# A change to a kernel

A Trainium2 kernel in Tile. Each change is traced through the code before it is run; then its result is given, and at the end why.

## The inputs

From the reference program:

~~~python
kernel_name = 'mk_gnn_resnorm_d1_gnn_r8_b42399'
_drawn_inputs = setup_inputs
def setup_inputs(seed: int=0):
    np.random.seed(seed)
    _w = jnp.asarray
    def _rec_inputs():
        import jax
        import jax.numpy as jnp
        _gk = jax.random.key(seed)
        x = -0.000202 + 1 * jax.random.normal(jax.random.fold_in(_gk, 1), (12500, 128), jnp.float32)
        _s = jax.random.randint(jax.random.fold_in(_gk, 2), (200000,), 0, 12500, jnp.int32)
        _d = jax.random.randint(jax.random.fold_in(_gk, 3), (200000,), 0, 12500, jnp.int32)
        _loop = jnp.arange(12500, dtype=jnp.int32)
        src = jnp.concatenate([_s, _d, _loop])
        dst = jnp.concatenate([_d, _s, _loop])
        _o = jnp.argsort(dst, stable=True)
        src = src[_o]
        dst = dst[_o]
        return (x, src, dst)
    x, src, dst = _rec_inputs()
    def _L0_gnn_setup():
        import jax, jax.numpy as jnp
        import numpy as np
        N_NODES = 6250
        N_EDGES = 100000
        IN_FEAT = 128
        OUT_FEAT = 128
        key = jax.random.key(seed)
        ks = jax.random.split(key, 9)
        s = 1.0 / np.sqrt(IN_FEAT)
        return {'x': jax.random.normal(ks[0], (N_NODES, IN_FEAT), dtype=jnp.float32), 'src': jax.random.randint(ks[1], (N_EDGES,), 0, N_NODES), 'dst': jax.random.randint(ks[2], (N_EDGES,), 0, N_NODES), 'W1': jax.random.uniform(ks[3], (IN_FEAT, OUT_FEAT), jnp.float32, -s, s), 'b1': jax.random.uniform(ks[4], (OUT_FEAT,), jnp.float32, -s, s), 'W2': jax.random.uniform(ks[5], (OUT_FEAT, 1), jnp.float32, -s, s), 'b2': jax.random.uniform(ks[6], (1,), jnp.float32, -s, s), 'W4': jax.random.uniform(ks[7], (IN_FEAT, OUT_FEAT), jnp.float32, -s, s), 'b4': jax.random.uniform(ks[8], (OUT_FEAT,), jnp.float32, -s, s)}
    _L0_gnn_all = _L0_gnn_setup()
    _L0_gnn_in = {k: v for k, v in _L0_gnn_all.items() if k in ('W1', 'b1', 'W2', 'b2', 'W4', 'b4')}
    del _L0_gnn_all
    return {'x': x, 'src': src, 'dst': dst, 'L0_gnn_W1': _L0_gnn_in['W1'], 'L0_gnn_b1': _L0_gnn_in['b1'], 'L0_gnn_W2': _L0_gnn_in['W2'], 'L0_gnn_b2': _L0_gnn_in['b2'], 'L0_gnn_W4': _L0_gnn_in['W4'], 'L0_gnn_b4': _L0_gnn_in['b4']}
def setup_inputs(seed=0):
    import zlib
    import numpy as np
    out = dict(_drawn_inputs(seed))
    spreads = {}
    factors = {'L0_gnn_b1': 26.638}
    for name, (base, spread) in spreads.items():
        noise = np.random.default_rng([zlib.crc32(name.encode()), seed]).standard_normal(out[name].shape)
        drawn = base * np.exp(spread * noise) if base else spread * noise
        out[name] = jnp.asarray(drawn.astype(out[name].dtype))
    for name, factor in factors.items():
        out[name] = (out[name] * factor).astype(out[name].dtype)
    return out
~~~

## The kernel

This version passes the check below. Parts that the changes do not touch are left out, as marked.

~~~python
from contextlib import ExitStack, contextmanager
import concourse.bass as bass
import concourse.tile as tile
from concourse import mybir
from concourse.bass import IndirectOffsetOnAxis, ds
from concourse.masks import make_identity
# ... lines 7 to 12 stand in the diff
OP = mybir.AluOpType
AX = mybir.AxisListType
SP = mybir.EngineType.SP
P = 128
D = 128
K = 8
BE = K * P
SUB = 2
WB = 96
SW = 41
AW = 130
G = 4
TC = 8
TG = 7
NZ = 9
AHEAD = 4
# ... lines 29 to 40 stand in the diff
EPS = 1e-5
@with_exitstack
def gnn_resnorm(
    ctx: ExitStack,
# ... lines 45 to 55 left out
):
    nc = tc.nc
    N = x.shape[0]
    E = src.shape[0]
    E1 = PLAIN * BE
    NS = PLAIN - (E1 - E) // CE
    NF = PLAIN + (E - E1) // CE
# ... lines 63 to 73 left out
    const = ctx.enter_context(tc.tile_pool(name="const", bufs=1))
    dram = ctx.enter_context(tc.tile_pool(name="dram", bufs=1, space=bass.MemoryType.DRAM))
    z = dram.tile([N, 2 * D], F32, name="z")
    ep = ctx.enter_context(tc.tile_pool(name="edges", bufs=1))
    pp = ctx.enter_context(tc.tile_pool(name="placed", bufs=2))
    sets = [(s0, min(P, NS - s0), min(P, NF - s0)) for s0 in range(PLAIN, NS, P)]
# ... lines 80 to 82 left out
    def set_of(s):
        s0 = 0 if s < PLAIN else PLAIN + (s - PLAIN) // P * P
# ... lines 85 to 90 left out
    def load(i):
        s0, n, full = sets[i]
        es = ep.tile([P, CE], I32, name="es")
# ... lines 94 to 122 left out
    ident = const.tile([P, P], F32, name="ident")
# ... lines 124 to 129 left out
    b4_r, b1_r, w2_r = rows["b4_r"], rows["b1_r"], rows["w2_r"]
    b2_c = const.tile([P, 1], F32, name="b2_c")
    nc.sync.dma_start(b2_c, bass.AP(tensor=b2.tensor, offset=b2.offset, ap=[[0, P], [1, 1]]))
    nc.sync.dma_start(wts[:, 1, :], W4)
    src_g = load_first(src, FIRST, MORE)
    dst_g = load_first(dst, FIRST, MORE)
# ... lines 136 to 138 left out
                   allow_small_or_imprecise_dtypes=True)
    iota_p = const.tile([P, 1], F32, name="iota_p")
    nc.gpsimd.iota(iota_p, pattern=[[0, 1]], base=0, channel_multiplier=1,
                   allow_small_or_imprecise_dtypes=True)
# ... lines 143 to 149 stand in the diff
    nc.vector.memset(ones_r, 1.0)
    cps = ctx.enter_context(tc.tile_pool(name="ps_c", bufs=1, space=bass.MemoryType.PSUM))
    fix = cps.tile([P, 512], F32, name="fix")
# ... lines 153 to 168 stand in the diff
            nc.vector.tensor_scalar(c, iota_p, float(n), v, op0=OP.is_ge, op1=OP.mult)
            return c
        ge = [at_least(f"ge{i}", i * SW) for i in range(4)]
# ... lines 172 to 177 left out
        nc.vector.memset(to, 1.0)
        place_c = const.tile([P, 1], F32, name="place_c")
        nc.vector.tensor_add(place_c, ge[1], ge[2])
        nc.vector.tensor_scalar(place_c, place_c, -float(SW), None, op0=OP.mult)
# ... lines 182 to 210 left out
        at = behind[WB:, 3 * SW:3 * SW + 3]
        nc.vector.tensor_scalar(at, lag[WB:, 3 * SW:3 * SW + 3], float(WB - 3 * SW), 4.25,
                                op0=OP.is_equal, op1=OP.mult)
        nc.vector.tensor_scalar(at, at, -4.0, None, op0=OP.add)
        place_w = const.tile([P, 1], F32, name="place_w")
        nc.vector.tensor_scalar(place_w, iota_p, -float(P), None, op0=OP.add)
        node_c = const.tile([P, 1], F32, name="node_c")
        nc.vector.tensor_scalar(node_c, iota_p, float(HT), None, op0=OP.mult)
        nc.vector.tensor_scalar(nid, iota_row[:, :HT], node_c, None, op0=OP.add)
        pair = const.tile([P, P // SUB], BF16, name="pair")
        nc.vector.tensor_add(pair, ident[:, 0::2], ident[:, 1::2])
        turn = []
        for h in range(SUB):
# ... lines 224 to 241 stand in the diff
    def tiles(s):
        return K if s < NF else KT
    def rows_of(s):
        if s < NH:
            t = zbuf[s // 2].rearrange("p k d -> p (k d)")[:, (s % 2) * BE:(s % 2 + 1) * BE]
# ... lines 247 to 250 left out
    def gather(s):
        (src_i, _, _), i = set_of(s)
        for k in range(tiles(s)):
# ... lines 254 to 257 left out
            at = (s * K + k) * 4 * len(chunks) // (NH * K) - 6
            if s < NH and 0 <= at < len(table_steps):
                waits.append((table_steps[at], mybir.DependencyClass.Sync))
# ... lines 261 to 264 left out
            gathers.append(ins)
    base_b = const.tile([1, NK], I32, name="base_b")
    base_f = const.tile([1, NS], F32, name="base_f")
    first_c = const.tile([P, NS], F32, name="first_c")
    base_c = const.tile([P, NK, SUB], F32, name="base_c")
    base_cs = base_c.rearrange("p b h -> p (b h)")
# ... lines 271 to 277 stand in the diff
        nc.vector.tensor_scalar(base_b[:, b0:b1_], base_r[:, c0:c1:SUB], float(N - WB), None,
                                op0=OP.min)
        nc.vector.tensor_copy(base_f[:, c0:c1], base_r[:, c0:c1])
        pb = ps.tile([P, G, P], F32, name="pw").rearrange("p g d -> p (g d)")[:, :c1 - c0]
        nc.tensor.matmul(pb, ones_r, base_f[:, c0:c1], start=True, stop=True)
        first = first_c[:, c0:c1]
        nc.vector.tensor_copy(first, pb)
        for h in range(SUB):
            nc.vector.tensor_scalar(base_c[:, b0:b1_, h], first[:, ::SUB],
                                    float(N - WB), None, op0=OP.min)
        nc.vector.tensor_scalar(first, first, float(N - SW), None, op0=OP.min)
        nc.vector.tensor_sub(far[:, c0:c1], first, base_cs[:, c0:c1])
        nc.vector.memset(far[WB:, c0:c1], 0.25)
# ... lines 291 to 311 left out
    def first_turned(t, ps):
# ... lines 313 to 315 left out
        pt = ps.tile([P, G, P], F32, name="pw")[:, 0, :n]
# ... lines 317 to 320 left out
    def place_first_dst(s0, m, ps, t):
        pt = first_turned(t, ps)
        def spread_k(t):
            t = t[:, s0:s0 + m].rearrange("p (o s) -> p o s", o=1)
            return t.to_broadcast([P, K, m])
        o = const.tile([P, K, FIRST], F32, name="f_o")[:, :, :m]
        nc.vector.tensor_tensor(o, pt, spread_k(first_c), op=OP.subtract)
        r = const.tile([P, K, FIRST], F32, name="f_r")[:, :, :m]
        nc.vector.tensor_tensor(r, pt, spread_k(base_cs), op=OP.subtract)
        for j, t in ((1, r), (2, o)):
            nc.scalar.activation(placed[0][j][:, :, s0:s0 + m], t, AF.Copy)
        check(r, WB)
        check(o, SW)
# ... lines 334 to 340 stand in the diff
        v.tensor_scalar(c[:, 0:1], d0, -float(BIG), float(NOT * BIG), op0=OP.mult, op1=OP.add)
        v.tensor_scalar(c[:, 1:2], d0, -float(N - SW), 0.0, op0=OP.add, op1=OP.max)
        v.tensor_scalar(c[:, 1:2], c[:, 1:2], -float(NOT), None, op0=OP.add)
        v.tensor_scalar(c[:, 2:3], bb, float(N - WB), float(NOT), op0=OP.min, op1=OP.add)
# ... lines 345 to 353 stand in the diff
                               op0=OP.add, op1=OP.add)
        yield
        t = ep.tile([P, CE], F32, name="et")[:n]
        nc.scalar.activation(t, ed[:, :CE], AF.Identity, scale=float(BIG), bias=c[:, 0:1])
        C = CE // 3
        for j in range(3):
# ... lines 360 to 366 stand in the diff
            nc.scalar.activation(step, step, AF.Square, accum_out=b[:, 4 + j:5 + j])
            nc.scalar.activation(q, q, AF.Square, accum_out=b[:, 7 + j:8 + j])
            yield
        v.tensor_add(b[:, 4:5], b[:, 4:5], b[:, 5:6])
        v.tensor_add(b[:, 4:5], b[:, 4:5], b[:, 6:7])
        v.tensor_sub(b[:, 4:5], b[:, 4:5], c[:, 3:4])
        v.memset(b[:, 5:7], 0.0)
# ... lines 374 to 423 stand in the diff
            v.tensor_tensor_scan(count, out_, most[:n].to_broadcast([n, C]),
# ... lines 425 to 461 stand in the diff
        f = ep.tile([P, CE], F32, name="es")[:n]
        low = w.bitcast(U16).rearrange("p (e h) -> p e h", h=2)[:, :BE, 0]
        nc.scalar.activation(f[:, :BE], low, AF.Copy)
        yield
        for e, to in ((f, src_i), (t, rel)):
            for k0 in range(0, K, G):
                pt = ps.tile([P, G, P], F32, name="pw")
                for j in range(G):
                    nc.tensor.transpose(pt[:, j, :n], e[:, (k0 + j) * P:(k0 + j + 1) * P],
                                        ident[:n, :n])
                nc.scalar.activation(to[:, k0:k0 + G, :n], pt[:, :, :n], AF.Copy)
# ... lines 473 to 480 stand in the diff
    ) as ps_l:
        parts, blocks = {}, {}
# ... lines 483 to 488 stand in the diff
            xt = zbuf[NX + 3 + h // 2].rearrange("p k d -> p (k d)")
            xt = xt[:, h % 2 * BE:(h % 2 + 1) * BE].rearrange("p (t d) -> p t d", d=D)
            nc.scalar.dma_start(
                xt[:np_, :m, :], x[n0:n0 + np_ * m, :].rearrange("(p t) d -> p t d", t=m))
            return xt
        def table_chunk(c, xt):
            n0, np_, m = chunks[c]
            zt = zbuf[NX + c % 3]
            py = ps_h.tile([P, K, D], F32, name="ph")
            for g0 in range(0, m, G):
                g = min(G, m - g0)
                px = ps_l.tile([P, G, P], F32, name="pd" if g0 else "pw")
# ... lines 501 to 507 stand in the diff
                                          start=True, stop=True)
                table_steps.append(pe)
            dve = nc.vector.tensor_copy(zt[:np_, :m, :D], py[:np_, :m, :])
            act = nc.scalar.activation(zt[:np_, :m, D:], xt[:np_, :m, :], AF.Copy)
# ... lines 512 to 515 left out
        def after(instructions):
            with ExitStack() as stack:
                for i in instructions:
                    stack.enter_context(tc.issue_after(i.ins))
                yield
        def load_block(b):
            base = nc.values_load(base_b[0:1, b:b + 1], engines=[SP], min_val=0, max_val=N - WB,
                                  skip_runtime_bounds_check_because="base_b is at most N - WB")
            xw = wp.tile([P, D], F32, name="xw", bufs=5)
            nc.sync.dma_start(xw[:WB], x[ds(base, WB), :])
            blocks[b] = {"base": base, "xw": xw}
            if b * SUB >= PLAIN:
                (_, _, rows_d), i = set_of(b * SUB)
                to_all = wp.tile([P, SUB, BE], BF16, name="to_all")
                nc.sync.dma_start(
# ... lines 531 to 543 stand in the diff
            nc.tensor.transpose(pw[:, :WB], d["xw"][:WB], ident[:WB, :WB])
            xwT = wp.tile([P, P], F32, name="xwT")
            nc.scalar.activation(xwT[:, :WB], pw[:, :WB], AF.Copy)
            pw = ps_l.tile([P, G, P], F32, name="pw")[:, :2, :]
            nc.tensor.matmul(pw[:WB], xwT[:, :WB], wts, start=True, stop=False)
            nc.tensor.matmul(pw[:WB, 1, :], ones_b[:, :WB], b4_3, start=False, stop=True)
            yu = yu_buf[b % len(yu_buf)]
            nc.scalar.activation(yu[:WB], pw[:WB], AF.Copy)
            d.update(u=yu[:, 1, :], yb=yu[:, 0, :])
            d["y3"] = part_y(b * SUB, SUB, d["yb"])
        def part_y(s, ns, yb):
            py = ps_l.tile([P, G, P], F32, name="pw")[:, :ns, :]
            for h in range(ns):
                pick = wp.tile([P, P], F32, name="pick")
# ... lines 558 to 569 left out
        def one_hot(s, half):
# ... lines 571 to 574 left out
            if s < PLAIN:
                (_, _, off), i = set_of(s)
                pd = ps_l.tile([P, G, P], F32, name="pd")
                pd = pd.rearrange("p k e -> p (k e)").bitcast(BF16)
                pd = pd.rearrange("p (k e) -> p k e", e=P)[:, :G, :]
# ... lines 580 to 585 left out
            elif half == 0:
                n = tiles(s)
                b, h = divmod(s, SUB)
                at = blocks[b]["to_all"].rearrange("p h (k e) -> p h k e", e=P)
                gap = oh[:3 * SW, :n, :]
                nc.scalar.activation(gap, at[:3 * SW, h, :n, :], AF.Abs, bias=away[:3 * SW])
                nc.scalar.activation(gap, gap, AF.Relu, scale=-1.0, bias=1.0)
        def spread_y(s):
            d = parts[s]
            b, h = divmod(s, SUB)
            d["ph"] = ps_h.tile([P, K, D], F32, name="ph")
            for k in range(tiles(s) if s >= NH else 0):
                nc.tensor.matmul(d["ph"][:, k, :], d["oh"][:, k, :], blocks[b]["y3"][h],
                                 start=True, stop=True)
# ... lines 600 to 606 stand in the diff
        def both(s):
            d = parts[s]
            b, h = divmod(s, SUB)
            for k0 in range(0, K, G):
# ... lines 611 to 617 stand in the diff
                    nc.tensor.matmul(ph, d["oh"][:, k0 + j, :], blocks[b]["y3"][h],
                                     start=True, stop=False)
                    nc.tensor.matmul(ph, xT[:, j, :], wneg, start=False, stop=True)
        def weights(s):
            n = tiles(s)
# ... lines 623 to 629 stand in the diff
                nc.vector.scalar_tensor_tensor(
                    h, d["ph"], 0.0, w2_f.to_broadcast([P, K, D]), op0=OP.max, op1=OP.mult)
            else:
                ph = d["ph"][:, :n, :]
                nc.vector.tensor_sub(ph, ph, zs[:, :n, :D])
                nc.vector.scalar_tensor_tensor(
# ... lines 636 to 683 stand in the diff
            b, h = divmod(s, SUB)
            bd = blocks[b]
# ... lines 686 to 694 stand in the diff
                                        None, op0=OP.is_equal)
                terms.append((sh[:WB, :WB], carry[0][:WB]))
            for i, (one, w) in enumerate(terms):
                nc.tensor.matmul(pa, one, w, start=h == 0 and i == 0,
                                 stop=h == 1 and i == len(terms) - 1)
            if h:
                total(b)
        def total(b):
            d = blocks[b]
            pa = d["pa"][:WB]
            a = wp.tile([P, AW], F32, name="a")
            nc.scalar.activation(a[:WB], pa, AF.Copy)
# ... lines 707 to 711 left out
        def normalize(b):
            d = blocks.pop(b)
            nc.vector.tensor_sub(own[:WB], own[:WB], d["a"][:WB, :D])
            if not batch:
                batch.append((wp.tile([P, LB, D], F32, name="v"),
                              wp.tile([P, LB, 2], F32, name="mv"), []))
            v, mv, of = batch[0]
# ... lines 719 to 726 left out
            if len(of) == LB or left < 3:
                m = len(of)
                sd = wp.tile([P, LB], F32, name="sd")
                nc.scalar.activation(sd[:WB, :m], mv[:WB, :m, 1], AF.Sqrt, bias=eps_c[:WB])
                nc.vector.reciprocal(sd[:WB, :m], sd[:WB, :m])
                ready.extend((base, v[:WB, j, :], mv[:WB, j, 0:1], sd[:WB, j:j + 1])
                             for j, base in enumerate(of))
                batch.clear()
            for _ in range(min(1 if left >= 12 else 3, len(ready))):
                base, vb, mean, rstd = ready.pop(0)
                o = wp.tile([P, D], F32, name="o", bufs=3)
                nc.vector.tensor_scalar(o[:WB], vb, mean, rstd, op0=OP.subtract, op1=OP.mult)
                nc.sync.dma_start(out[ds(base, WB), :], o[:WB])
            assert left or not ready
        def fetch(b):
            if b < NK:
# ... lines 743 to 748 stand in the diff
            done.append(table_chunk(c, xts[c]))
        first = place_first_src(0, FIRST, ps_l, src_f)
        gathered = [0]
# ... lines 752 to 762 left out
        with after(done[1]):
            place_first_dst(0, FIRST, ps_l, dst_f)
            place_c, m12, m2, yu_buf, behind, ones_b, b4_3, hot_c = constants()
            place_w = hot_c[0]
# ... lines 767 to 775 left out
        with after(done[7]):
            bases(FIRST, NS, ps_l)
            check_bases()
            place_first_src(FIRST, MORE, ps_l, src_g)
            place_first_dst(FIRST, MORE, ps_l, dst_g)
        turns = {s0 - P + AHEAD: i for i, (s0, _, _) in enumerate(sets) if i}
        edges = {}
        with after(done[9]):
            window(0)
            for s in (0, 1):
                one_hot(s, 0)
# ... lines 787 to 804 stand in the diff
                fetch(b + 2)
                if b + 1 < NK:
                    window(b + 1)
            if s + AHEAD < NS:
                gather(s + AHEAD)
            if s >= NH and s + 2 < NS:
# ... lines 811 to 820 stand in the diff
                if s == NS - 1:
                    weighted.append(weigh(s))
            if s % SUB == 0 and b > 1:
                with after(weighted if s == NS else []):
                    normalize(b - 2)
            if s % SUB and b + 1 in hot_blocks:
# ... lines 827 to 829 left out
            if s + 2 < NS and tiles(s + 2) > G:
                one_hot(s + 2, 1)
            if s % SUB == 0 and b + 1 in hot_blocks:
# ... lines 833 to 843 stand in the diff
            normalize(NK - 1)
    bad_i = const.tile([P, 1], I32, name="bad_i")
    with tc.tile_pool(name="post_ps", bufs=1, space=bass.MemoryType.PSUM) as pps:
        one = const.tile([P, 1], F32, name="one")
        nc.vector.tensor_reduce(one, bad, AX.X, OP.max)
        pb = pps.tile([P, P], F32, name="pb2")
        nc.tensor.transpose(pb, one.to_broadcast([P, P]), ident)
        nc.vector.tensor_reduce(one, pb, AX.X, OP.max)
        nc.vector.tensor_scalar(bad_i, one, 0.0, None, op0=OP.is_gt)
    flag = nc.values_load(bad_i[0:1, 0:1], min_val=0, max_val=1)
    with tc.If(flag > 0):
        any_dst(tc, x, out, src, dst, wneg, wts, b1, W2, b2_c, b4, b4_r, ident, iota_row, iota_p, eps_c)
def any_dst(tc, x, out, src, dst, wneg, wts, b1, W2, b2_c, b4, b4_r, ident, iota_row, iota_p, eps_c):
    nc = tc.nc
    N = x.shape[0]
    E = src.shape[0]
    NT = -(-N // P)
    NF = N // P
    NR = (NT + 1) * P
    groups = [(t, min(TG, NF - t), P) for t in range(0, NF, TG)]
    if N % P:
        groups.append((NF, 1, N % P))
    with tc.tile_pool(name="g_dram", bufs=1, space=bass.MemoryType.DRAM) as dram:
        z = dram.tile([NR, 2 * D], F32, name="z")
        acc = dram.tile([NR, AW], F32, name="acc")
        with tc.tile_pool(name="g_pre", bufs=1) as ep:
# ... lines 870 to 879 left out
        with tc.tile_pool(name="g_tab", bufs=2) as tp, tc.tile_pool(
            name="g_tab_ps", bufs=2, space=bass.MemoryType.PSUM
        ) as tps:
            for t0, nt, n in groups:
                xs = tp.tile([P, TG, D], F32, name="gx")
# ... lines 885 to 890 left out
                for j in range(nt):
                    px = tps.tile([P, P], F32, name="gpx")
                    nc.tensor.transpose(px[:, :n], xs[:n, j, :], ident[:n, :n])
                    xT = tp.tile([P, P], F32, name="gxT")
# ... lines 895 to 899 left out
        with tc.tile_pool(name="gen1", bufs=1) as g1, tc.tile_pool(
            name="gen", bufs=2
        ) as gp, tc.tile_pool(name="gen_ps", bufs=2, space=bass.MemoryType.PSUM) as gps:
# ... lines 903 to 907 left out
            w2_r = g1.tile([P, D], F32, name="w2_r")
# ... lines 909 to 911 left out
            def block(e0, n_k, n_p):
# ... lines 913 to 921 left out
                for k, n in enumerate([n_p] * n_k):
# ... lines 923 to 931 left out
                    hs = gp.tile([P, D], F32, name="ghs")
                    lg = gp.tile([P, 1], F32, name="glg")
# ... lines 934 to 940 left out
                    pd = gps.tile([P, P], F32, name="gpd")
# ... lines 942 to 952 left out
                    nc.vector.scalar_tensor_tensor(
                        e[:n, :n], same[:n, :n], 1.0, lower[:n, :n], op0=OP.mult, op1=OP.mult,
                        accum_out=c[:n, 0:1])
# ... lines 956 to 958 left out
                    to = gp.tile([P, 1], I32, name="gto")
# ... lines 960 to 963 left out
            whole = E // BE * BE
# ... lines 965 to 970 left out
        with tc.tile_pool(name="g_fin", bufs=2) as fp, tc.tile_pool(
            name="g_fin_ps", bufs=2, space=bass.MemoryType.PSUM
        ) as fps:
            for t0, nt, n in groups:
                for j in range(nt):
# ... lines 976 to 978 left out
                    xs = fp.tile([P, D], F32, name="fx")
                    nc.sync.dma_start(xs[:n], x[r0:r0 + n, :])
                    px = fps.tile([P, P], F32, name="fpx")
                    nc.tensor.transpose(px[:, :n], xs[:n], ident[:n, :n])
                    xT = fp.tile([P, P], F32, name="fxT")
# ... lines 984 to 1007 left out
def kernel(**inputs):
# ... lines 1009 to 1013 left out
    for name in _INS:
        a = _np.ascontiguousarray(inputs[name])
        arrays[f"in_{name}_dram"] = a
        args.append(nc.dram_tensor(f"in_{name}_dram", a.shape, mybir.dt.from_np(a.dtype), kind="ExternalInput").ap())
    shape = tuple(inputs['x'].shape)
    args.append(nc.dram_tensor("out_0_dram", shape, F32, kind="ExternalOutput").ap())
# ... lines 1020 to 1023 left out
~~~

## The check

Each version is built for the chip and then run in the instruction-level simulator with its race detector on. The run must end, and the outputs must be finite and agree with the reference within bounds. A version can fail by a data race, a semaphore race, a deadlock, NaN or inf, wrong values, a read of memory that it has not written, or a refusal by the build. The simulator fills memory that was never written with NaN and refuses most reads of bytes that still belong to an earlier tile. Tile gives a tile its slot at its first write; tiles of one tag take their slots in the order in which the code first writes them, while other ready work may be reordered; a deadlock over slots is found when the kernel is built.

## Change 1, to the kernel above

~~~diff
--- before.py
+++ after.py
@@ -7,6 +7,7 @@
 from concourse._compat import with_exitstack
 F32 = mybir.dt.float32
 BF16 = mybir.dt.bfloat16
+F16 = mybir.dt.float16
 I32 = mybir.dt.int32
 U16 = mybir.dt.uint16
 AF = mybir.ActivationFunctionType
@@ -29,12 +30,14 @@
 LB = 6
 NH = 8
 FIRST = P // K
-MORE = 2
+MORE = 4
 PLAIN = FIRST + MORE
 HS = 64
+HR = 2
+HB = 8
 HT = 9
 HOT = P * HT
-CE = 1116
+CE = 1182
 PM = 31
 BIG = 1 << 16
 NOT = P
@@ -143,7 +146,8 @@
     lag = const.tile([P, P], F32, name="lag")
     nc.gpsimd.iota(lag, pattern=[[-1, P]], base=0, channel_multiplier=1,
                    allow_small_or_imprecise_dtypes=True)
-    wneg = const.tile([P, D], F32, name="wneg")
+    wni = const.tile([P, 2, D], F32, name="wni")
+    wneg = wni[:, 0, :]
     eps_c = const.tile([P, 1], F32, name="eps_c")
     nc.vector.memset(eps_c, EPS)
     ones_r = const.tile([1, P], F32, name="ones_r")
@@ -153,16 +157,17 @@
     iota_f = fix[:, :WB].rearrange("p (o m) -> p o m", o=1)
     own = fix[:, WB:WB + D]
     nid = fix[:, WB + D:WB + D + HT]
-    bits = fix[:, WB + D + HT:WB + D + HT + 186 + 64].bitcast(I32)
-    gate = fix[:, 512 - 3 * K:].rearrange("p (i k) -> p i k", k=K)
+    bits = fix[:, WB + D + HT:512 - 2 * K].bitcast(I32)
+    gate = fix[:, 512 - 2 * K:].rearrange("p (i k) -> p i k", k=K)
     w2_f = w2_r.rearrange("p (o m) -> p o m", o=1)
     YB = WB + 3
     oh_buf = [const.tile([P, K, P], BF16, name=f"oh{i}") for i in range(2)]
-    to = const.tile([P, P], F32, name="to")
+    to = const.tile([P, HR, P], F32, name="to")
     away = const.tile([P, 1], F32, name="away")
     def constants():
         nc.vector.tensor_copy(ident_b, ident)
         nc.vector.tensor_scalar_mul(wneg, wts[:, 0, :], -1.0)
+        nc.vector.tensor_copy(wni[:, 1, :], ident)
         nc.scalar.activation(fix[:, :WB], iota_row[:, :WB], AF.Copy)
         def at_least(name, n, v=1.0):
             c = const.tile([P, 1], F32, name=name)
@@ -224,18 +229,25 @@
             turn.append(const.tile([P, 1], F32, name=f"turn{h}"))
             nc.vector.tensor_reduce(turn[h], ident[:, h::2], AX.X, OP.add)
         most = const.tile([P, 1], F32, name="most")
-        nc.vector.memset(most, float(SW + HS))
+        nc.vector.memset(most, float(SW + HR * HS))
         apart = const.tile([P, PM], F32, name="apart")
         nc.vector.tensor_scalar(apart, iota_row[:, :PM], 2048.0, None, op0=OP.mult)
+        aparts = [apart]
+        for r in range(1, HR):
+            a = const.tile([P, PM], F32, name=f"apart{r}")
+            nc.vector.tensor_scalar(a, apart, -float(r * HOT), None, op0=OP.add)
+            aparts.append(a)
         return (place_c, m12, m2, yu_buf, behind, ones_b, b4_3,
-                (place_w, pair, turn, apart, most))
-    wx_buf = [const.tile([P, K, AW], F32, name=f"wx{i}") for i in range(3)]
+                (place_w, pair, turn, aparts, most))
+    wx_buf = [const.tile([P, K, AW], F32, name=f"wx{i}") for i in range(2)]
     for t in wx_buf:
         nc.vector.memset(t[:, :, D + 1:], 1.0)
-    wxh_buf = [const.tile([P, AW], F32, name=f"wxh{i}") for i in range(3)]
+    wxh_buf = [const.tile([P, HR, AW], F32, name=f"wxh{i}") for i in range(2)]
     for t in wxh_buf:
-        nc.vector.memset(t[:, D + 1:], 1.0)
-    hot_t = const.tile([P, HT, 2 * D], F32, name="hot_t")
+        nc.vector.memset(t[:, :, D + 1:], 1.0)
+    tabs = const.tile([P, HR, HT, 3, D], BF16, name="tabs")
+    xT_buf = [const.tile([P, G, P], F32, name=f"xT{i}") for i in range(HR)]
+    of_buf = const.tile([P, 2, HT // 3, HB * HS], BF16, name="of")
     hots = {}
     zbuf = [const.tile([P, K, 2 * D], F32, name=f"zbuf{i}") for i in range(NZ)]
     NX = NH // 2
@@ -271,7 +283,7 @@
     far = const.tile([P, NS], F32, name="far")
     step_c = const.tile([P, NK], F32, name="step_c")
     nc.vector.memset(step_c[:, 0:1], 0.0)
-    bad = const.tile([P, 12 + 13 * len(sets)], F32, name="bad")
+    bad = const.tile([P, 12 + 14 * len(sets)], F32, name="bad")
     nc.vector.memset(bad, 0.0)
     def bases(c0, c1, ps):
         b0, b1_ = c0 // SUB, c1 // SUB
@@ -334,7 +346,7 @@
     def place(i, ps, es, ed, bb):
         s0, n, full = sets[i]
         es, ed, bb = es[:n], ed[:n], bb[:n]
-        pair, turn, apart, most = hot_c[1:]
+        pair, turn, aparts, most = hot_c[1:]
         v = nc.vector
         c = ep.tile([P, 6], F32, name="col")[:n]
         d0, nxt = ed[:, 0:1], ed[:, CE:]
@@ -345,9 +357,9 @@
         v.tensor_sub(c[:, 2:3], d0, c[:, 2:3])
         v.tensor_sub(c[:, 3:4], nxt, d0)
         v.tensor_scalar(c[:, 5:6], c[:, 2:3], -float(P), None, op0=OP.add)
-        b = bad[:n, 12 + 13 * i:25 + 13 * i]
+        b = bad[:n, 12 + 14 * i:26 + 14 * i]
         v.tensor_scalar(b[:, 0:1], c[:, 3:4], -float(SW - 1), None, op0=OP.add)
-        v.tensor_scalar(b[:full, 1:2], c[:full, 3:4], -1.0, float(CE - BE - HS),
+        v.tensor_scalar(b[:full, 1:2], c[:full, 3:4], -1.0, float(CE - BE - HR * HS),
                         op0=OP.mult, op1=OP.add)
         v.tensor_scalar(b[:, 2:3], c[:, 2:3], -1.0, -float(NOT), op0=OP.mult, op1=OP.add)
         v.scalar_tensor_tensor(b[:full, 3:4], c[:full, 2:3], float(NOT - WB + 1), c[:full, 3:4],
@@ -360,7 +372,7 @@
             at = slice(j * C, (j + 1) * C)
             step = ps.tile([P, G, P], F32, name="pw").rearrange("p g d -> p (g d)")[:n, :C]
             v.tensor_sub(step, ed[:, j * C + 1:(j + 1) * C + 1], ed[:, at])
-            q = ep.tile([P, C], F32, name="eq")[:n]
+            q = ep.tile([P, P * G], F32, name="eq")[:n, :C]
             v.tensor_sub(q, es[:, at], ed[:, at])
             v.tensor_mul(q, q, step)
             v.scalar_tensor_tensor(t[:, at], step, 0.0, t[:, at], op0=OP.is_equal, op1=OP.mult)
@@ -374,50 +386,64 @@
         v.tensor_add(t, t, es)
         yield
         key = ep.tile([P, CE + 1], F32, name="ed")[:n, :CE]
-        v.tensor_tensor(
-            key.rearrange("p (a m) -> p a m", m=PM), t.rearrange("p (a m) -> p a m", m=PM),
-            apart[:n].rearrange("p (o m) -> p o m", o=1).to_broadcast([n, CE // PM, PM]), op=OP.add)
-        yield
-        v.scalar_tensor_tensor(key, es, float(HOT), key, op0=OP.is_lt, op1=OP.mult)
-        yield
-        top = ep.tile([P, HS], F32, name="top")[:n]
-        for j in range(0, HS, 8):
-            v.max(top[:, j:j + 8], key)
+        hi = ep.tile([P, HR, HS], F16, name="hi")[:n]
+        hd = ep.tile([P, HR, HS], BF16, name="hd")[:n]
+        hrel = pp.tile([P, HR, P // SUB], F32, name="hrel")
+        nb = -(-n // SUB)
+        for r in range(HR):
+            apart = aparts[r][:n]
+            whole = CE // PM * PM
+            v.tensor_tensor(
+                key[:, :whole].rearrange("p (a m) -> p a m", m=PM),
+                t[:, :whole].rearrange("p (a m) -> p a m", m=PM),
+                apart.rearrange("p (o m) -> p o m", o=1).to_broadcast([n, CE // PM, PM]), op=OP.add)
+            if whole < CE:
+                v.tensor_tensor(key[:, whole:], t[:, whole:], apart[:, :CE - whole], op=OP.add)
             yield
-            v.match_replace(key, top[:, j:j + 8], key, -1.0)
+            if r:
+                v.scalar_tensor_tensor(key, es, float(r * HOT), key, op0=OP.is_ge, op1=OP.mult)
+                yield
+            v.scalar_tensor_tensor(key, es, float((r + 1) * HOT), key, op0=OP.is_lt, op1=OP.mult)
             yield
-        v.tensor_scalar(b[:full, 12:13], top[:full, HS - 1:], -1.0, float(NOT * BIG),
-                        op0=OP.mult, op1=OP.add)
-        hs = ep.tile([P, CE // 3], I32, name="eq")[:n, :4 * HS].rearrange("p (a m) -> p a m", m=HS)
-        ti = hs[:, 3, :]
-        v.tensor_copy(ti, top)
-        v.tensor_scalar(hs[:, 0, :], ti, 2047, None, op0=OP.bitwise_and)
-        v.tensor_scalar(hs[:, 1, :], ti, BIG.bit_length() - 1, None, op0=OP.logical_shift_right)
-        hd = ep.tile([P, 2, HS], F32, name="hd")[:n]
-        v.tensor_copy(hd[:, 0, :], hs[:, 0, :])
-        v.tensor_scalar(hd[:, 1, :], hs[:, 1, :], c[:, 5:6], None, op0=OP.add)
-        hot_d = dram.tile([P, 2, HS], F32, name=f"hot_d{i}")
-        nc.sync.dma_start(hot_d[:n, :, :], hd)
-        hr = ep.tile([P, SUB * HS], BF16, name="hr")[:n]
-        for h in range(SUB):
-            v.tensor_scalar(hr[:, h * HS:(h + 1) * HS], hd[:, 1, :], turn[h][:n], None, op0=OP.mult)
-        nb = -(-n // SUB)
-        pt = ps.tile([P, G, P], F32, name="pw")[:, 0, :nb]
-        nc.tensor.matmul(pt, hr, pair[:n, :nb], start=True, stop=True)
-        hrel = pp.tile([P, P // SUB], F32, name="hrel")
-        nc.scalar.activation(hrel[:, :nb], pt, AF.Copy, bias=float(P))
-        hots[s0] = hot_d, hrel
-        yield
+            top = ep.tile([P, HS], F32, name="top")[:n]
+            for j in range(0, HS, 8):
+                v.max(top[:, j:j + 8], key)
+                yield
+                v.match_replace(key, top[:, j:j + 8], key, -1.0)
+                yield
+            v.scalar_tensor_tensor(t, key, 0.0, t, op0=OP.is_ge, op1=OP.mult)
+            v.tensor_scalar(b[:full, 12 + r:13 + r], top[:full, HS - 1:], -1.0, float(NOT * BIG),
+                            op0=OP.mult, op1=OP.add)
+            hs = ep.tile([P, P * G], I32, name="eq")[:n, :4 * HS]
+            hs = hs.rearrange("p (a m) -> p a m", m=HS)
+            ti = hs[:, 3, :]
+            v.tensor_copy(ti, top)
+            v.tensor_scalar(hs[:, 0, :], ti, 2047, None, op0=OP.bitwise_and)
+            v.tensor_scalar(hs[:, 1, :], ti, BIG.bit_length() - 1, None, op0=OP.logical_shift_right)
+            v.tensor_copy(hi[:, r, :], hs[:, 0, :])
+            v.tensor_scalar(hd[:, r, :], hs[:, 1, :], c[:, 5:6], None, op0=OP.add)
+            hr = ep.tile([P, SUB * HS], BF16, name="hr")[:n]
+            for h in range(SUB):
+                v.tensor_scalar(hr[:, h * HS:(h + 1) * HS], hd[:, r, :], turn[h][:n], None,
+                                op0=OP.mult)
+            pt = ps.tile([P, G, P], F32, name="pw")[:, 0, :nb]
+            nc.tensor.matmul(pt, hr, pair[:n, :nb], start=True, stop=True)
+            nc.scalar.activation(hrel[:, r, :nb], pt, AF.Copy, bias=float(P))
+            yield
+        hot_s = dram.tile([HR, P, HS], F16, name=f"hot_s{i}")
+        hot_r = dram.tile([P, HR, HS], BF16, name=f"hot_r{i}")
+        nc.sync.dma_start(hot_s[:, :n, :].rearrange("r p e -> p r e"), hi)
+        nc.sync.dma_start(hot_r[:n], hd)
+        hots[s0] = hot_s, hot_r, hrel, n
         w = ep.tile([P, CE], I32, name="ew")[:n]
         C = CE // 6
         for j in range(6):
             at = slice(j * C, (j + 1) * C)
             pw = ps.tile([P, G, P], F32, name="pw").rearrange("p g d -> p (g d)")[:n]
-            kept, count = pw[:, :C], pw[:, C:2 * C]
-            v.tensor_scalar(kept, t[:, at], float(NOT * BIG), None, op0=OP.is_ge)
-            q = ep.tile([P, 2 * C], F32, name="eq")[:n]
-            keep, out_ = q[:, :C], q[:, C:]
-            v.scalar_tensor_tensor(keep, key[:, at], 0.0, kept, op0=OP.is_ge, op1=OP.mult)
+            count = pw[:, :C]
+            q = ep.tile([P, P * G], F32, name="eq")[:n]
+            keep, out_ = q[:, :C], q[:, C:2 * C]
+            v.tensor_scalar(keep, t[:, at], float(NOT * BIG), None, op0=OP.is_ge)
             v.scalar_tensor_tensor(w[:, at], t[:, at], float((2 * NOT - 1) * BIG), keep,
                                    op0=OP.min, op1=OP.mult)
             v.tensor_scalar(out_, keep, -1.0, 1.0, op0=OP.mult, op1=OP.add)
@@ -425,37 +451,45 @@
                                  c[:, 4:5] if j else 0.0, op0=OP.add, op1=OP.min)
             v.tensor_copy(c[:, 4:5], count[:, C - 1:])
             move = out_.bitcast(I32)
-            v.scalar_tensor_tensor(move, count, float(BIG << 8), keep, op0=OP.mult, op1=OP.mult)
-            v.tensor_tensor(w[:, at], w[:, at], move, op=OP.bitwise_or)
+            v.scalar_tensor_tensor(move, count, -128.0, keep, op0=OP.add, op1=OP.mult)
+            v.scalar_tensor_tensor(w[:, at], move, 24, w[:, at], op0=OP.logical_shift_left,
+                                   op1=OP.bitwise_or)
             yield
         v.tensor_sub(b[:full, 10:11], c[:full, 4:5], c[:full, 3:4])
-        v.tensor_scalar(b[:full, 10:11], b[:full, 10:11], -float(HS), None, op0=OP.add)
+        v.tensor_scalar(b[:full, 10:11], b[:full, 10:11], -float(HR * HS), None, op0=OP.add)
         v.tensor_scalar(b[:full, 11:12], b[:full, 10:11], -1.0, None, op0=OP.mult)
-        C = CE // 6
-        for r in range((SW + HS).bit_length()):
+        R = (SW + HR * HS).bit_length()
+        assert R == 8
+        for r in range(R):
             u = ep.tile([P, CE], I32, name="ew" if r % 2 else "et")[:n]
             m = 1 << r
+            C = bits.shape[1] - m
             for c0 in range(0, CE, C):
                 c2 = min(c0 + C + m, CE)
                 c1 = c2 - m
                 bit = bits[:n, :c2 - c0]
-                v.tensor_scalar(bit, w[:, c0:c2], 7 - r, 31,
-                                op0=OP.logical_shift_left, op1=OP.arith_shift_right)
+                if r < R - 1:
+                    v.tensor_scalar(bit, w[:, c0:c2], 7 - r, 31,
+                                    op0=OP.logical_shift_left, op1=OP.arith_shift_right)
+                else:
+                    v.tensor_scalar(bit, w[:, c0:c2], 0, -1, op0=OP.is_gt, op1=OP.mult)
                 v.scalar_tensor_tensor(u[:, c0:c2], bit, -1, w[:, c0:c2],
                                        op0=OP.bitwise_xor, op1=OP.bitwise_and)
                 v.copy_predicated(u[:, c0:c1].bitcast(F32), bit[:, m:m + c1 - c0],
                                   w[:, c0 + m:c1 + m].bitcast(F32))
                 yield
+                if c2 == CE:
+                    break
             w = u
         to = ep.tile([P, CE + 1], I32, name="ed")[:n, :BE]
         v.tensor_scalar(to, w[:, :BE], BIG.bit_length() - 1, 2 * NOT - 1,
                         op0=OP.logical_shift_right, op1=OP.bitwise_and)
-        off = ep.tile([P, BE], BF16, name="off")
+        off = ep.tile([P, P * G], F32, name="eq").bitcast(BF16)
         nc.scalar.activation(off[:n], to, AF.Identity, bias=c[:, 1:2])
         rows_d = dram.tile([P, BE], BF16, name=f"off_d{i}")
         nc.sync.dma_start(rows_d[:n, :], off[:n])
         yield
-        t = ep.tile([P, CE], F32, name="ew")[:n]
+        t = ep.tile([P, CE], F32, name="et")[:n]
         nc.scalar.activation(t[:, :BE], to, AF.Identity, bias=c[:, 2:3])
         src_i = pp.tile([P, K, P], I32, name="src_i")
         rel = pp.tile([P, K, P], BF16, name="rel")
@@ -473,8 +507,6 @@
                 yield
         placed[s0] = src_i, rel, rows_d
     with tc.manual_schedule(engines={SP}), tc.tile_pool(name="work", bufs=2) as wp, tc.tile_pool(
-        name="tab", bufs=2
-    ) as tp, tc.tile_pool(
         name="ps_h", bufs=2, space=bass.MemoryType.PSUM
     ) as ps_h, tc.tile_pool(
         name="ps_l", bufs=1, space=bass.MemoryType.PSUM
@@ -483,6 +515,10 @@
         carry = [None]
         batch = []
         ready = []
+        xTs = []
+        def next_xT():
+            xTs.append(xT_buf[len(xTs) % len(xT_buf)])
+            return xTs[-1]
         def table_load(c):
             n0, np_, m = chunks[c]
             h = c % 4
@@ -501,7 +537,7 @@
                 for j in range(g):
                     pe = nc.tensor.transpose(px[:, j, :np_], xt[:np_, g0 + j, :], ident[:np_, :np_])
                 table_steps.append(pe)
-                xT = tp.tile([P, G, P], F32, name="txT")
+                xT = next_xT()
                 nc.scalar.activation(xT[:, :g, :np_], px[:, :g, :np_], AF.Copy)
                 for j in range(g):
                     pe = nc.tensor.matmul(py[:np_, g0 + j, :], xT[:, j, :np_], wts[:, 0, :],
@@ -531,13 +567,21 @@
                     to_all.rearrange("p h e -> p (h e)"),
                     rows_d[i:i + SUB, :].rearrange("(o h) e -> o (h e)", o=1).to_broadcast([P, SUB * BE]))
                 blocks[b]["to_all"] = to_all
-                (hot_d, _), j = hot_set(b)
-                hot_all = wp.tile([P, SUB, 2, HS], F32, name="hot_all")
+                (hot_s, hot_r, _, n), _ = hot_set(b)
+                hot_rel = wp.tile([P, SUB, HR, HS], BF16, name="hot_rel")
                 nc.sync.dma_start(
-                    hot_all.rearrange("p h a e -> p (h a e)"),
-                    hot_d[i:i + SUB, :, :].rearrange("(o h) a e -> o (h a e)", o=1).to_broadcast(
-                        [P, SUB * 2 * HS]))
-                blocks[b]["hot_all"] = hot_all
+                    hot_rel.rearrange("p h r e -> p (h r e)"),
+                    hot_r[i:i + SUB].rearrange("(o h) r e -> o (h r e)", o=1).to_broadcast(
+                        [P, SUB * HR * HS]))
+                blocks[b]["hot_rel"] = hot_rel
+                for r in range(HR):
+                    i0, m = hot_batch(r, i, n)
+                    if i == i0:
+                        t = hot_src[r] = wp.tile([P, HB * HS], F16, name=f"hot_src{r}", bufs=1)
+                        nc.sync.dma_start(
+                            t[:, :m * HS],
+                            hot_s[r, i:i + m, :].rearrange("(o p) e -> o (p e)", o=1).to_broadcast(
+                                [P, m * HS]))
         def window(b):
             d = blocks[b]
             pw = ps_l.tile([P, G, P], F32, name="pw")[:, 0, :]
@@ -600,7 +644,7 @@
         def one_hot_w(s):
             n = tiles(s)
             (_, rel, _), i = set_of(s)
-            ow = wp.tile([P, K, WB], F32, name="ow", bufs=3)[:, :n, :]
+            ow = wp.tile([P, K, WB], F32, name="ow", bufs=2)[:, :n, :]
             nc.vector.tensor_tensor(ow, iota_f.to_broadcast([P, n, WB]),
                                     rel[:, :n, i:i + 1].to_broadcast([P, n, WB]), op=OP.is_equal)
             parts[s]["ow"] = ow
@@ -611,7 +655,7 @@
                 px = ps_l.tile([P, G, P], F32, name="pw")
                 for j in range(G):
                     nc.tensor.transpose(px[:, j, :], rows_of(s)[:, k0 + j, :], ident)
-                xT = tp.tile([P, G, P], F32, name="txT")
+                xT = next_xT()
                 nc.scalar.activation(xT, px, AF.Copy)
                 for j in range(G):
                     ph = d["ph"][:, k0 + j, :]
@@ -623,7 +667,7 @@
             d = parts[s]
             zs = rows_of(s)
             xs = zs if s < NH else zs[:, :, D:]
-            wx = wx_buf[s % 3]
+            wx = wx_buf[s % 2]
             h = d["ph"]
             if s < NH:
                 both(s)
@@ -636,48 +680,89 @@
                     h[:, :n, :], ph, 0.0, w2_f.to_broadcast([P, n, D]), op0=OP.max, op1=OP.mult)
             lg = wp.tile([P, K], F32, name="lg")
             summed = nc.vector.tensor_reduce(lg[:, :n], h[:, :n, :], AX.X, OP.add)
-            nc.scalar.activation(gate[:, s % 3, :n], lg[:, :n], AF.Sigmoid, bias=b2_c)
+            nc.scalar.activation(gate[:, s % 2, :n], lg[:, :n], AF.Sigmoid, bias=b2_c)
             nc.scalar.activation(wx[:, :n, D], lg[:, :n], AF.Sigmoid, bias=b2_c)
             return summed
         def weigh(s):
             n = tiles(s)
             zs = rows_of(s)
             xs = zs if s < NH else zs[:, :, D:]
-            w = gate[:, s % 3, :n].rearrange("p (k e) -> p k e", e=1)
-            return nc.vector.tensor_tensor(wx_buf[s % 3][:, :n, :D], xs[:, :n, :],
+            w = gate[:, s % 2, :n].rearrange("p (k e) -> p k e", e=1)
+            return nc.vector.tensor_tensor(wx_buf[s % 2][:, :n, :D], xs[:, :n, :],
                                            w.to_broadcast([P, n, D]), op=OP.mult)
         def hot_set(b):
             s0 = PLAIN + (b * SUB - PLAIN) // P * P
             return hots[s0], (b * SUB - s0) // SUB
+        def hot_batch(r, i, n):
+            lead = r * HB // HR
+            i0 = (i + lead) // HB * HB - lead
+            return max(i0, 0), min(i0 + HB, n) - max(i0, 0)
+        def tables():
+            xs = of_buf.rearrange("p a t e -> p (a t e)").bitcast(F32)[:, :HT * D]
+            xs = xs.rearrange("p (t d) -> p t d", d=D)
+            for r in range(HR):
+                nc.sync.dma_start(
+                    xs, x[r * HOT:(r + 1) * HOT, :].rearrange("(p t) d -> p t d", t=HT))
+                for c in range(3):
+                    nc.scalar.activation(tabs[:, r, :, c, :], xs, AF.Copy)
+                    if c < 2:
+                        nc.vector.tensor_sub(xs, xs, tabs[:, r, :, c, :])
+        def hot_fetch(b, groups):
+            (_, _, _, n), j = hot_set(b)
+            for r in range(HR):
+                i0, m = hot_batch(r, j * SUB, n)
+                if i0 != j * SUB:
+                    continue
+                w = m * HS
+                for g in groups:
+                    if g == 0:
+                        hot_x[r] = ps_l.tile([P, G, P], F32, name="pd").rearrange("p g e -> p (g e)")
+                    of = of_buf[:, g % 2, :, :w]
+                    T = HT // 3
+                    nc.vector.tensor_tensor(
+                        of, hot_src[r][:, :w].rearrange("p (o e) -> p o e", o=1).to_broadcast([P, T, w]),
+                        nid[:, g * T:(g + 1) * T].rearrange("p (t e) -> p t e", e=1).to_broadcast(
+                            [P, T, w]), op=OP.is_equal)
+                    for t in range(T):
+                        for c in range(3):
+                            nc.tensor.matmul(
+                                hot_x[r][:, :w], tabs[:, r, g * T + t, c, :], of[:, t, :],
+                                start=g == 0 and t == 0 and c == 0,
+                                stop=g == 2 and t == T - 1 and c == 2)
+                    if g == 2:
+                        nc.scalar.activation(
+                            xT_buf[r].rearrange("p g e -> p (g e)")[:, :w], hot_x[r][:, :w], AF.Copy)
         def hot_one_hot(b):
-            d = blocks[b]
-            at = d["hot_all"].rearrange("p h (o a) e -> p o a h e", o=1)
-            d["of"] = wp.tile([P, HT, P], F32, name="of", bufs=1)
-            nc.vector.tensor_tensor(
-                d["of"].rearrange("p t (h e) -> p t h e", e=HS),
-                at[:, :, 0, :, :].to_broadcast([P, HT, SUB, HS]),
-                nid.rearrange("p (t o e) -> p t o e", o=1, e=1).to_broadcast([P, HT, SUB, HS]),
-                op=OP.is_equal)
-            nc.vector.tensor_scalar(to[:WB].rearrange("p (h e) -> p h e", e=HS), at[:WB, 0, 1, :, :],
+            at = blocks[b]["hot_rel"].rearrange("p h r e -> p r h e")
+            nc.vector.tensor_scalar(to[:WB].rearrange("p r (h e) -> p r h e", e=HS), at[:WB],
                                     place_w[:WB], None, op0=OP.is_equal)
         def hot_rows(b):
             d = blocks[b]
-            d["px"] = ps_l.tile([P, G, P], F32, name="pd")[:, :2, :]
-            for t in range(HT):
-                nc.tensor.matmul(d["px"], d["of"][:, t, :], hot_t[:, t, :], start=t == 0, stop=False)
-            nc.tensor.matmul(d["px"][:, 0, :], to[:YB], d["yb"][:YB], start=False, stop=True)
+            (_, _, _, n), j = hot_set(b)
+            px = ps_l.tile([P, G, P], F32, name="pd").rearrange("p (r a) e -> p r a e", a=2)
+            d["px"] = px
+            for r in range(HR):
+                i0, _ = hot_batch(r, j * SUB, n)
+                xT = xT_buf[r][:, (j * SUB - i0) // SUB, :]
+                nc.tensor.matmul(px[:, r], xT, wni, start=True, stop=False)
+                nc.tensor.matmul(px[:, r, 0, :], to[:YB, r, :], d["yb"][:YB], start=False, stop=True)
         def hot_weights(b):
-            (_, hrel), j = hot_set(b)
+            (_, _, hrel, _), j = hot_set(b)
             d = blocks[b]
             wx = d["wxh"] = wxh_buf[b % len(wxh_buf)]
-            h = wp.tile([P, D], F32, name="hh", bufs=1)
-            lg = wp.tile([P, 1], F32, name="lgh")
-            nc.vector.scalar_tensor_tensor(
-                h, d["px"][:, 0, :], 0.0, w2_r, op0=OP.max, op1=OP.mult, accum_out=lg)
-            nc.scalar.activation(wx[:, D:D + 1], lg, AF.Sigmoid, bias=b2_c)
-            nc.scalar.activation(wx[:, :D], d["px"][:, 1, :], AF.Copy, scale=wx[:, D:D + 1])
-            d["owh"] = wp.tile([P, WB], F32, name="owh", bufs=3)
-            nc.vector.tensor_scalar(d["owh"], fix[:, :WB], hrel[:, j:j + 1], None, op0=OP.is_equal)
+            lg = wp.tile([P, HR], F32, name="lgh")
+            for r in range(HR):
+                h = wp.tile([P, D], F32, name="hh", bufs=1)
+                nc.vector.scalar_tensor_tensor(
+                    h, d["px"][:, r, 0, :], 0.0, w2_r, op0=OP.max, op1=OP.mult,
+                    accum_out=lg[:, r:r + 1])
+            nc.scalar.activation(wx[:, :, D], lg, AF.Sigmoid, bias=b2_c)
+            for r in range(HR):
+                nc.scalar.activation(wx[:, r, :D], d["px"][:, r, 1, :], AF.Copy,
+                                     scale=wx[:, r, D:D + 1])
+            d["owh"] = wp.tile([P, HR, WB], F32, name="owh")
+            nc.vector.tensor_tensor(d["owh"], iota_f.to_broadcast([P, HR, WB]),
+                                    hrel[:, :, j:j + 1].to_broadcast([P, HR, WB]), op=OP.is_equal)
         def add_up(s):
             n = tiles(s)
             d = parts.pop(s)
@@ -686,9 +771,9 @@
             if h == 0:
                 bd["pa"] = ps_l.tile([P, AW], F32, name="pa")
             pa = bd["pa"][:WB]
-            terms = [(d["ow"][:, k, :], wx_buf[s % 3][:, k, :]) for k in range(n)]
+            terms = [(d["ow"][:, k, :], wx_buf[s % 2][:, k, :]) for k in range(n)]
             if h and b in hot_blocks:
-                terms.append((bd["owh"], bd["wxh"]))
+                terms.extend((bd["owh"][:, r, :], bd["wxh"][:, r, :]) for r in range(HR))
             if h and carry[0] is not None:
                 sh = wp.tile([P, P], F32, name="sh")
                 nc.vector.tensor_scalar(sh[:WB, :WB], lag[:WB, :WB], step_c[:WB, b:b + 1],
@@ -743,6 +828,7 @@
                 load_block(b)
         hot_blocks = range(PLAIN // SUB, NK)
         xts, done = [], []
+        hot_src, hot_x = {}, {}
         def chunk():
             c = len(done)
             xts.extend(table_load(i) for i in range(len(xts), min(c + 3, len(chunks))))
@@ -787,18 +873,16 @@
                 one_hot(s, 1)
                 if s == 0:
                     spread_y(0)
-        for s in range(NS + 2):
+        for s in range(NS + 1):
             if s in turns:
                 edges[s + 3] = turns[s], load(turns[s])
             if s in edges:
                 i, loaded = edges.pop(s)
                 steps = place(i, ps_l, *loaded)
             if s == NH:
-                nc.sync.dma_start(
-                    hot_t, z[:HOT, :].rearrange("(p t) d -> p t d", t=HT))
-                nc.scalar.activation(hot_t[:, :, :D], hot_t[:, :, :D], AF.Copy, scale=-1.0)
+                tables()
             if s % 2 == 0 or s < PLAIN - 3:
-                for _ in range(4 if s < PLAIN - 4 else 1):
+                for _ in range(5 if s < PLAIN - 4 else 1):
                     next(steps, None)
             b = s // SUB
             if s % SUB == 0:
@@ -811,10 +895,8 @@
                 one_hot(s + 2, 0)
             if s + 1 < NS:
                 spread_y(s + 1)
-            if s < NS - 1:
+            if s < NS:
                 one_hot_w(s)
-            if s == NS - 2:
-                one_hot_w(s + 1)
             if s < NS:
                 summed = weights(s)
                 weighted = [summed]
@@ -833,11 +915,14 @@
                 hot_one_hot(b + 1)
             if s < NS - 1:
                 weigh(s)
-            if s > 1:
+            if s > 0:
                 with after(weighted if s >= NS else []):
-                    add_up(s - 2)
+                    add_up(s - 1)
             if s % SUB == 0 and b + 1 in hot_blocks:
+                hot_fetch(b + 1, (2,))
                 hot_rows(b + 1)
+            if s % SUB and b + 2 in hot_blocks:
+                hot_fetch(b + 2, (0, 1))
             if s % 2 and s > PLAIN - 3:
                 next(steps, None)
         with after(weighted):
~~~

### Trace

1. The diff in order.
- Constants: `F16`; `MORE` 2→4 (`PLAIN` 20), `HR=2`, `HB=8`, `CE` 1116→1182.
- `wneg` becomes half of `wni`. In the PSUM tile `fix`, `bits` becomes columns 233 to 496 and `gate` the last 16. `to` gains an `HR` axis.
- `aparts` is new. `wx_buf` and `wxh_buf` go to two. `hot_t` is replaced by `tabs`, `xT_buf` and `of_buf`. `bad` takes 14 columns a set.
- `place`: two hot selections, DRAM tiles `hot_s` and `hot_r`, an 8-bit count in `w`, a shift loop with variable `C`, and `off` under tag `eq`.
- Pool `tab` is removed in favour of `next_xT`. `load_block` loads `hot_rel` and batched `hot_src{r}`.
- `ow` bufs 3→2; indices `s % 3` become `s % 2`.
- `tables`, `hot_batch` and `hot_fetch` are new; `hot_one_hot`, `hot_rows`, `hot_weights` and `add_up` are adapted.
- Main loop: `NS + 1` trips, five steps early on, `add_up(s - 1)`, and `hot_fetch` calls in two parts.

2. Sizes. E = 200000·2 + 12500 = 412500 and E1 = 20480, so 392020 edges remain. 392020 / 1182 = 331.66, giving NS = 352, NF = 351, NK = 176. The sets are (20, 128), (148, 128) and (276, 76). `CE // 3` = 394 fits 512 columns, and `CE // 6` = 197 divides evenly. `whole` = 38·31 = 1178, and the last four columns have their own add. Every column of `key` is written.

3. Is the wider count encoded correctly? `most` = 41 + 128 = 169, so eight bits are needed. `move` = (count − 128)·keep lies in −128..41, and shifting by 24 leaves the low seven count bits intact with the top bit inverted. Rounds 0 to 6 extract bit 24+r by a left shift of 7−r. Round 7 uses `is_gt` 0 times −1: positive means count ≥ 128, while dropped entries are 0 and give 0. That closes.

4. Does the shift loop fit `bits`? The width is 496 − 233 = 263. For r = 0, C = 262 and c0 = 0, 262, 524, 786, 1048. For r = 7, m = 128 and C = 135; c0 = 945 gives c2 = 1182, then `break`. Each slice is at most 263 wide, and each next chunk starts at the previous c1. Round 7 ends in `ew`, so `t` rightly moves to `et`. This closes on `C = bits.shape[1] - m`.

5. Do the keys stay exact? A useful key is at most 255·65536 + 30·2048 + 2047, below 2^24. Pass r = 1 subtracts 1152, so the low 11 bits hold src − 1152. `hi` holds at most 2047, exact in F16; the relative rows in `hd` are small integers, exact in BF16. For the short last row the padding is set in lines left out, so whether pass r = 1 can take a zero key from a real edge there is not settled.

6. Does `place` finish before set 0 is used? The rounds yield 5·6 + 6 + 8 = 44 times, the two selections 19 + 20, and the rest about 18, near 101. By the fetch at s = 16 the loop has supplied 16·5 + 1 = 81. The old version needed about 79 against 57 supplied, so at least 22 come from lines left out; the new one needs about 20. No shortage is shown.

7. `hot_src{r}` has bufs=1. A batch loads where `i == i0`. For r = 0 that is i = 0, 8, 16; for r = 1 it is i = 0, 4, 12. Loads for one r are at least two blocks apart, and group 2 of a block is read one block after its load. The overwrite question closes.

8. PSUM space: `ps_h` takes two tiles of two banks, `fix` one, and `pw`, `pd`, `pa` one each in `ps_l`, which has `bufs=1`. That is eight banks, so `pd` has exactly one slot. The changes in SBUF nearly cancel: `tabs` 13824 and `of_buf` 6144 come in, `hot_t` 9216, the old `of` 4608, one `wx` 4160 and one `ow` 3072 go out. The total cannot be formed from the printed lines.

9. `hot_fetch`, first trip. `hot_blocks` starts at 10, and at s = 17, b = 8 the loop runs `hot_fetch(b + 2, (0, 1))` for block 10. `hot_set(10)` gives s0 = 20, j = 0, n = 128.
- r = 0: lead = 0, `hot_batch` returns (0, 8).
- r = 1: lead = 4, `(0 + 4) // 8 * 8 - 4` = −4, and `max(i0, 0)` makes it 0, so the result is (0, 4).
Neither takes `if i0 != j * SUB: continue`. Both open a batch on this block.

10. Slots on that trip. r = 0, g = 0 executes `hot_x[r] = ps_l.tile([P, G, P], F32, name="pd")`, and its matmuls take the slot. g = 1 adds to it. Group 2 is not in this call, so `stop=g == 2 ...` and the copy out to `xT_buf[0]` are still to come. Then r = 1, g = 0 asks for a second `pd` tile, whose first matmul needs the single slot.

11. Can the group 2 work of r = 0 be moved ahead, since other ready work may be reordered? It comes from `hot_fetch(b + 1, (2,))` at s = 18. There `of = of_buf[:, g % 2, :, :w]` with g = 2 is half 0. The last writer of half 0 before it is r = 1, g = 0, and that data is read by the r = 1, g = 0 matmuls. So the new compare must wait for those reads. They wait for the `pd` slot, and the slot waits for the r = 0 group 2 matmuls and the copy from `hot_x[0]`, which need that compare. The cycle is closed: slot → r = 0 group 2 → `of_buf` half 0 → r = 1 group 0 → slot. No reordering breaks it.

12. Is this an exception at block 10 only? Ordinary batches interleave: i = 4 opens only r = 1 and i = 8 only r = 0, so one `pd` accumulates, is copied out, and `hot_rows` takes the slot afterwards. The collision recurs at each set start, blocks 74 and 138, through the same clamp.

13. Remaining places. `nid` is the only PSUM input of the `of` compare, and `iota_f` the only one of the `owh` compare, within the one-PSUM-input rule the Trainium skill gives for VectorE in "PSUM — Partial Sum Buffer". `tabs` and `of` are both BF16. In `hot_rows` each r opens its own columns with `start=True` and finishes before the next r, so clearing the bank's bits does not break an open sum. `add_up(s - 1)` reads `wx_buf[(s - 1) % 2]` before trip s + 1 rewrites it.

14. Weighing. The last-row padding is only a possible fault. The one-slot `pd` cycle at block 10 follows from printed lines, holds on every schedule, and is met when the kernel is built, before any value exists. The forecast is a deadlock over the `pd` slot, starting at `hot_fetch(10, (0, 1))`.

Verdict before the run: it deadlocks (chance of passing: 4 in 100).

### Result

The version deadlocked.

~~~text
DeadlockException: Deadlock detected!
Tile hot_src1_3086 (needed by I-3087, InstDMACopy from kernel.py::581) is waiting for a slot of tag 'hot_src1' (without tag= or offset=, a tile's tag is its name) of pool 'work' (bufs=1); all of that tag's slots are held by hot_src1_2674.
Tile pd_2866 (needed by I-2868, InstMatmult from kernel.py::728) is waiting for a slot of tag 'pd' (without tag= or offset=, a tile's tag is its name) of pool 'ps_l' (bufs=1); all of that tag's slots are held by pd_2845.
Tile ph_3325 (needed by I-3326, InstMatmult from kernel.py::642) is waiting for a slot of tag 'ph' (without tag= or offset=, a tile's tag is its name) of pool 'ps_h' (bufs=2); all of that tag's slots are held by ph_3136, ph_3210.
Tile lg_3223 (needed by I-3224, InstTensorReduce from kernel.py::682) is waiting for a slot of tag 'lg' (without tag= or offset=, a tile's tag is its name) of pool 'work' (bufs=2); all of that tag's slots are held by lg_3053, lg_3149.
Tile sh_3541 (needed by I-3542, InstTensorScalarPtr from kernel.py::779) is waiting for a slot of tag 'sh' (without tag= or offset=, a tile's tag is its name) of pool 'work' (bufs=2); all of that tag's slots are held by sh_3163, sh_3352.
Tile pick_3666 (needed by I-3667, InstTensorScalarPtr from kernel.py::602) is waiting for a slot of tag 'pick' (without tag= or offset=, a tile's tag is its name) of pool 'work' (bufs=2); all of that tag's slots are held by pick_3475, pick_3478.
If the tiles on a line above must be live at the same time, raise bufs= for their tag or give some of them another tag.
  line 1105, in kernel: with tile.TileContext(nc) as tc:
~~~

## Trying a fix

Steps 9 to 11 found this: `pd_2866` waits for the one `pd` slot held by `pd_2845`, the unfinished r = 0 sum. The waits on `hot_src1`, `ph`, `lg`, `sh` and `pick` likely queue behind it. A repair must finish r = 0 before r = 1 opens at every set start.

~~~diff
--- before.py
+++ after.py
@@ -710,4 +710,6 @@
         def hot_fetch(b, groups):
             (_, _, _, n), j = hot_set(b)
+            if j == 0:
+                groups = (0, 1, 2) if 0 in groups else ()
             for r in range(HR):
                 i0, m = hot_batch(r, j * SUB, n)
~~~

At blocks 10, 74 and 138 each r now runs groups 0, 1, 2 and its copy in the earlier call, so `pd` and `of_buf` half 0 are free before r = 1 opens. `hot_rows` of the preceding block is already issued, so writing `xT_buf` early is ordered. No memory is added. The main remaining risk is wrong values that the deadlock hid, notably padding of the short last row; passing is moderately likely. Chance of passing: 70 in 100.

The patched version produced NaN or inf.

~~~text
NonfiniteError: ew_1227 has 559 nan elements, 1.666865458015267%
~~~

### A second try, on top of the first

The deadlock is gone; a fault it hid now shows. `ew_1227` has 559 NaN; at 1.66687 percent the read holds 33536 elements, 128 by 262, which is `w[:, c0 + m:c1 + m].bitcast(F32)` at r = 0. Kept words have bit 23 set because `keep` demands `NOT * BIG`. At count 127, `move` is -1, so its top byte is 255 and bits 23 to 30 are all ones: NaN as F32. The old limit of 105 avoided this; step 3 missed the float view. As long as the words move through the float view, the repair must keep exact bits yet never fill that exponent. Putting count bit 0 in the sign and bits 1 to 7 in 24 to 30 would need count 254, above 169. Every round then extracts from its new place.

~~~diff
--- before.py
+++ after.py
@@ -452,5 +452,11 @@
             v.tensor_copy(c[:, 4:5], count[:, C - 1:])
             move = out_.bitcast(I32)
-            v.scalar_tensor_tensor(move, count, -128.0, keep, op0=OP.add, op1=OP.mult)
+            v.scalar_tensor_tensor(move, count, 1.0, keep, op0=OP.mult, op1=OP.mult)
+            odd = keep.bitcast(I32)
+            v.tensor_scalar(odd, move, 31, 31,
+                            op0=OP.logical_shift_left, op1=OP.arith_shift_right)
+            v.scalar_tensor_tensor(w[:, at], odd, 31, w[:, at], op0=OP.logical_shift_left,
+                                   op1=OP.bitwise_or)
+            v.tensor_scalar(move, move, 1, None, op0=OP.logical_shift_right)
             v.scalar_tensor_tensor(w[:, at], move, 24, w[:, at], op0=OP.logical_shift_left,
                                    op1=OP.bitwise_or)
@@ -469,9 +475,9 @@
                 c1 = c2 - m
                 bit = bits[:n, :c2 - c0]
-                if r < R - 1:
-                    v.tensor_scalar(bit, w[:, c0:c2], 7 - r, 31,
+                if r:
+                    v.tensor_scalar(bit, w[:, c0:c2], 8 - r, 31,
                                     op0=OP.logical_shift_left, op1=OP.arith_shift_right)
                 else:
-                    v.tensor_scalar(bit, w[:, c0:c2], 0, -1, op0=OP.is_gt, op1=OP.mult)
+                    v.tensor_scalar(bit, w[:, c0:c2], 0, -1, op0=OP.is_lt, op1=OP.mult)
                 v.scalar_tensor_tensor(u[:, c0:c2], bit, -1, w[:, c0:c2],
                                        op0=OP.bitwise_xor, op1=OP.bitwise_and)
~~~

With counts at most 169, the seven bits below the sign reach 84, so no kept word can be NaN; dropped words stay zero. Round 0 tests the sign and round r shifts left by 8 - r to reach bit 23 + r. `odd` reuses `keep` after its last read, so space is unchanged. Integer operations on reused buffers and any later wrong value, such as last-row padding, remain risks, but passing is more likely than not. Chance of passing: 72 in 100.

The patched version passed the check.

The run confirms that the deadlock and the NaN are both gone; the patched version was not run on a chip. What a chip would do with a word of full exponent in `copy_predicated` is not shown by these runs. "A repair must finish r = 0 before r = 1 opens" is too strong: finishing r = 1 first would also break the cycle. Running group 2 of r = 1 early is not needed for the cycle; that group's deferral at set starts is given up. The integer hunks passed together, and none was tested alone.

## Why change 1 failed

The first rule is in the code and the stated slot behaviour: `ps_l` has `bufs=1`, so a `pd` sum left open across calls excludes every other `pd` tile until its copy out, and `of_buf` is one fixed buffer reused in code order. Before the change, `hot_rows` filled its `pd` tile in one call with the compare already issued by `hot_one_hot`, and no second hot sum could be open beside it.

The second fault came from the wider range of the count. Integer words that `copy_predicated` moves through a float view must not have all eight exponent bits set, because the check reads such words as NaN or inf. The view in `copy_predicated` is old. It was safe while the top byte held a count of at most `SW + HS`; with `HR * HS` the count can reach 169, and at 127 its seven low bits, together with bit 23, fill the exponent. The subtraction of 128 only inverts the sign bit.

On a chip. The build stops while the instructions are being ordered, so no program exists and nothing reaches a chip.

The trace in hindsight. The forecast was right. Steps 9 to 11 decided it, and step 12 rightly made the clamp recur at every set start. Step 3 was wrong to close: it checked that the count bits could be extracted, but not the F32 view through which the shift loop moves the words. The deadlock hid that, since no value exists before the build ends. Step 5 left the short row's padding open and step 6 leaned on left-out yields. The patched version passes with both as they were, so neither failed on the check's inputs; the padding is not thereby shown to be safe for other edges.

To carry over. When an accumulation tile of a one-slot tag stays open across calls, run the first index of every set, clamps included, and see whether a second tile of that tag is asked for before the first is closed. Then check whether any dependency, such as a shared fixed buffer, orders the closing work behind that second request. When packed integers pass through a float view, also test the whole range of each field for a full exponent.
